# Order of the PE prologue around the first Q/K projections and the output-bias products in the `attn` bank

A Trainium2 kernel in raw Bass, reviewed for correctness before it was run.

## The reference

~~~python
import numpy as np
import jax
import jax.numpy as jnp
def _softmax(x, axis=-1):
    return jax.nn.softmax(x, axis=axis)
def _gelu(x):
    return jax.nn.gelu(x, approximate=True)
def _silu(x):
    return jax.nn.silu(x)
def _sigmoid(x):
    return jax.nn.sigmoid(x)
def _layernorm(x, axis=-1, eps=1e-05):
    m = jnp.mean(x, axis=axis, keepdims=True)
    v = jnp.var(x, axis=axis, keepdims=True)
    return (x - m) / jnp.sqrt(v + eps)
def _scatter_add(tgt, idx, src, axis=0):
    return tgt.at[idx].add(src)
def _segment_sum(src, seg, n):
    return jax.ops.segment_sum(src, seg, n)
kernel_name = 'mk_conv_seq_d1_conv_nhwc128_r2_e515cf'
def setup_inputs(seed: int=0):
    np.random.seed(seed)
    _w = jnp.asarray
    def _rec_inputs():
        import jax
        import jax.numpy as jnp
        _gk = jax.random.key(seed)
        x = -0.0002928 + 1 * jax.random.normal(jax.random.fold_in(_gk, 1), (8, 32, 32, 64), jnp.float32)
        return x
    x = _rec_inputs()
    def _L0_conv_setup():
        import jax, jax.numpy as jnp
        import numpy as np
        GROUPS = 8
        EPS = 1e-05
        def group_norm(x, gamma, beta):
            B, H, W, C = x.shape
            g = GROUPS
            xg = x.reshape(B, H, W, g, C // g)
            mean = jnp.mean(xg, axis=(1, 2, 4), keepdims=True)
            var = jnp.var(xg, axis=(1, 2, 4), keepdims=True)
            xg = (xg - mean) / jnp.sqrt(var + EPS)
            return gamma * xg.reshape(B, H, W, C) + beta
        key = jax.random.key(seed)
        ks = jax.random.split(key, 6)
        B, H, W, C = (8, 32, 32, 64)
        s = 1.0 / np.sqrt(C)
        return {'x': jax.random.normal(ks[0], (B, H, W, C), jnp.float32), 'gamma': jnp.ones((C,), jnp.float32), 'beta': jnp.zeros((C,), jnp.float32), 'wq': jax.random.normal(ks[1], (C, C), jnp.float32) * s, 'bq': jnp.zeros((C,), jnp.float32), 'wk': jax.random.normal(ks[2], (C, C), jnp.float32) * s, 'bk': jnp.zeros((C,), jnp.float32), 'wv': jax.random.normal(ks[3], (C, C), jnp.float32) * s, 'bv': jnp.zeros((C,), jnp.float32), 'wp': jax.random.normal(ks[4], (C, C), jnp.float32) * s, 'bp': jnp.zeros((C,), jnp.float32)}
    _L0_conv_all = _L0_conv_setup()
    _L0_conv_in = {k: v for k, v in _L0_conv_all.items() if k in ('gamma', 'beta', 'wq', 'bq', 'wk', 'bk', 'wv', 'bv', 'wp', 'bp')}
    del _L0_conv_all
    return {'x': x, 'L0_conv_gamma': _L0_conv_in['gamma'], 'L0_conv_beta': _L0_conv_in['beta'], 'L0_conv_wq': _L0_conv_in['wq'], 'L0_conv_bq': _L0_conv_in['bq'], 'L0_conv_wk': _L0_conv_in['wk'], 'L0_conv_bk': _L0_conv_in['bk'], 'L0_conv_wv': _L0_conv_in['wv'], 'L0_conv_bv': _L0_conv_in['bv'], 'L0_conv_wp': _L0_conv_in['wp'], 'L0_conv_bp': _L0_conv_in['bp']}
def reference(x, L0_conv_gamma, L0_conv_beta, L0_conv_wq, L0_conv_bq, L0_conv_wk, L0_conv_bk, L0_conv_wv, L0_conv_bv, L0_conv_wp, L0_conv_bp):
    import jax
    import jax.numpy as jnp
    def _L0_conv_ref(x, gamma, beta, wq, bq, wk, bk, wv, bv, wp, bp):
        import jax, jax.numpy as jnp
        import numpy as np
        GROUPS = 8
        EPS = 1e-05
        def group_norm(x, gamma, beta):
            B, H, W, C = x.shape
            g = GROUPS
            xg = x.reshape(B, H, W, g, C // g)
            mean = jnp.mean(xg, axis=(1, 2, 4), keepdims=True)
            var = jnp.var(xg, axis=(1, 2, 4), keepdims=True)
            xg = (xg - mean) / jnp.sqrt(var + EPS)
            return gamma * xg.reshape(B, H, W, C) + beta
        B, H, W, C = x.shape
        scale = jnp.asarray(C, jnp.float32) ** (-0.5)
        xn = group_norm(x, gamma, beta)
        N = H * W
        xf = xn.reshape(B, N, C)
        q = xf @ wq + bq
        k = xf @ wk + bk
        v = xf @ wv + bv
        attn = jnp.einsum('bnc,bmc->bnm', q, k) * scale
        attn = jax.nn.softmax(attn, axis=-1)
        out = jnp.einsum('bnm,bmc->bnc', attn, v)
        out = out @ wp + bp
        return (xf + out).reshape(B, H, W, C)
    def _gn(v, G=32, eps=1e-05):
        B_, H_, W_, C_ = v.shape
        g = v.reshape(B_, H_, W_, G, C_ // G)
        m = jnp.mean(g, axis=(1, 2, 4), keepdims=True)
        s = jnp.var(g, axis=(1, 2, 4), keepdims=True)
        return ((g - m) / jnp.sqrt(s + eps)).reshape(v.shape)
    def _ln_c(v, eps=1e-06):
        m = jnp.mean(v, axis=-1, keepdims=True)
        s = jnp.var(v, axis=-1, keepdims=True)
        return (v - m) / jnp.sqrt(s + eps)
    def _ln_t(v, eps=1e-05):
        m = jnp.mean(v, axis=-1, keepdims=True)
        s = jnp.var(v, axis=-1, keepdims=True)
        return (v - m) / jnp.sqrt(s + eps)
    def _to_tokens(v):
        B_, H_, W_, C_ = v.shape
        return v.reshape(B_, H_ * W_, C_)
    def _from_tokens(t, like):
        return t.reshape(like.shape)
    x = _L0_conv_ref(x, L0_conv_gamma, L0_conv_beta, L0_conv_wq, L0_conv_bq, L0_conv_wk, L0_conv_bk, L0_conv_wv, L0_conv_bv, L0_conv_wp, L0_conv_bp)
    return x
_drawn_inputs = setup_inputs
def setup_inputs(seed=0):
    import zlib
    import numpy as np
    out = dict(_drawn_inputs(seed))
    spreads = {'L0_conv_gamma': (1.0, 0.2),
     'L0_conv_beta': (0.0, 0.1),
     'L0_conv_bq': (0.0, 0.562),
     'L0_conv_bk': (0.0, 0.8),
     'L0_conv_bv': (0.0, 0.1),
     'L0_conv_bp': (0.0, 0.1)}
    factors = {}
    for name, (base, spread) in spreads.items():
        noise = np.random.default_rng([zlib.crc32(name.encode()), seed]).standard_normal(out[name].shape)
        drawn = base * np.exp(spread * noise) if base else spread * noise
        out[name] = jnp.asarray(drawn.astype(out[name].dtype))
    for name, factor in factors.items():
        out[name] = (out[name] * factor).astype(out[name].dtype)
    return out
~~~

## The kernel before

This version failed with a data race:

~~~text
PsumBankConflict: PSUM bank conflict (core 0): PE WRITE(attn) and the earlier DVE READ(attn) both use PSUM bank 6, partitions 0-31, and nothing orders them: the earlier instruction is DVE instruction #19 and engine PE is only synchronized with DVE instructions through #17. Two engines may not access one 2048-byte PSUM bank within the same 32-partition quadrant at the same time, reads included and whether or not their bytes overlap (here partitions 0-127 on DVE and 0-127 on PE): the bank is one single-ported RAM per partition and the hardware does not arbitrate. On trn2 the NEFF runs to completion and NRT reports TRAINIUM_NC_ERROR_TYPE_PSUM_COLLISION (NRT_EXEC_COMPLETED_WITH_ERR, code 1004), a colliding read can return corrupted data and a colliding Activation or DVE write is mostly dropped; measured for every pairing of a PE write, an Activation read or write and a DVE read or write in one block, clean across quadrants and across banks. Order the two with a semaphore wait, or put them on different banks. (neuron-cc's scheduler fences such pairs, in a pass concourse does not run; Tile serializes the accesses to each PSUM bank.)
Prior Instruction I-788 : DVE TensorTensor out=[dt.float32@bias_k_set:[[1, 128], [1, 1]]] in=[dt.float32@attn_set+65:[[512, 128], [1, 1]], dt.float32@packed_set+515:[[517, 128], [1, 1]]] op=AluOpType.add  update:S[bias_qk_done]++1
[cut]
~~~

~~~python
import numpy as np
import concourse.bass as bass
from concourse import mybir
from contextlib import ExitStack
def attention_block(nc, x, bp, beta, gamma, packed_in, out):
    fp32 = mybir.dt.float32
    fp32r = mybir.dt.float32r
    ALU = mybir.AluOpType
    ACT = mybir.ActivationFunctionType
    AX = mybir.AxisListType
    BATCH, HEIGHT, WIDTH, C = x.shape
    PIXELS = HEIGHT * WIDTH
    P = 128
    T = PIXELS // P
    HALF = PIXELS // 2
    PAIRS = T // 2
    NORM_GROUPS = 8
    WIDTH_OF_GROUP = C // NORM_GROUPS
    DEN_TILES = 4
    ROWS = P // DEN_TILES
    SCALE = float(C) ** -0.5
    EPS = 1e-5
    RING = 3
    SUMS = T - 1
    DMA = 16
    x_nat = x.rearrange("b h w c -> b (h w) c").rearrange("b (p t) c -> b p (t c)", p=P)
    out_nat = out.rearrange("b h w c -> b (h w) c").rearrange("b (p t) c -> b p (t c)", p=P)
    def in_all_partitions(v):
        return v.rearrange("(o c) -> o c", o=1).to_broadcast([P, C])
    ctx = ExitStack()
    with ctx:
        def sb(name, shape, dt=fp32):
            return ctx.enter_context(nc.sbuf_tensor(name, shape, dt))
        def ps(name, shape):
            return ctx.enter_context(nc.psum_tensor(name, shape, fp32))
        def sem(name):
            return ctx.enter_context(nc.semaphore(name))
        packed = sb("packed", [P, packed_in.shape[1]])
        identity = packed[:, 0:P]
        wq2 = packed[:, P:2 * P]
        wk2 = packed[:, 2 * P:3 * P]
        w_v_turned = packed[0:C, 3 * P:3 * P + C]
        w_p = packed[0:C, 3 * P + C:4 * P]
        gamma_col = packed[:, 4 * P:4 * P + 1]
        beta_col = packed[:, 4 * P + 1:4 * P + 2]
        bq_col = packed[:, 4 * P + 2:4 * P + 3]
        bk_col = packed[:, 4 * P + 3:4 * P + 4]
        bv_col = packed[0:C, 4 * P + 4:4 * P + 5]
        wq_hi = sb("wq_hi", [P, P], fp32r)
        wq_lo = sb("wq_lo", [P, P], fp32r)
        wk_hi = sb("wk_hi", [P, P], fp32r)
        wk_lo = sb("wk_lo", [P, P], fp32r)
        w_vp = sb("w_vp", [P, P])
        w_vp_s = [sb(f"w_vp_s{u}", [P, P]) for u in range(2)]
        ones = sb("ones", [P, P])
        average = sb("average", [P, P])
        minus_ones = sb("minus_ones", [P, P])
        guard = sb("guard", [P, P], fp32r)
        minus_half = sb("minus_half", [P, 1 + NORM_GROUPS])
        table_use = sb("table_use", [P, 1])
        beta_wide = sb("beta_wide", [C, P])
        bv_wide = sb("bv_wide", [C, P])
        bias_q = sb("bias_q", [P, 1])
        bias_k = sb("bias_k", [P, 1])
        bp_all = sb("bp_all", [P, C])
        beta_all = sb("beta_all", [P, C])
        gamma_all = sb("gamma_all", [P, C])
        beta_bp = sb("beta_bp", [P, C])
        bias_out = sb("bias_out", [P, C])
        x_in = [sb(f"x_in{z}", [P, T * C]) for z in range(BATCH)]
        values = [sb(f"values{z}", [P, T * C]) for z in range(BATCH)]
        residual = [sb(f"residual{z}", [P, T * C]) for z in range(BATCH)]
        sum1 = sb("sum1", [P, BATCH, NORM_GROUPS])
        sum2 = sb("sum2", [P, BATCH, NORM_GROUPS])
        var_eps = sb("var_eps", [P, BATCH, 1 + NORM_GROUPS])
        rstd = sb("rstd", [P, BATCH, 1 + NORM_GROUPS])
        gain_col = sb("gain_col", [P, BATCH])
        gain_row = sb("gain_row", [P, BATCH, C])
        chunk_max = sb("chunk_max", [P, BATCH, T])
        inv_den = sb("inv_den", [P, BATCH, T])
        squares = sb("squares", [P, T * C])
        sum2_wide = [sb(f"sum2_wide{u}", [P, P]) for u in range(2)]
        scaled = sb("scaled", [P, T * C])
        xn_hi = sb("xn_hi", [P, HALF], fp32r)
        xn_lo = sb("xn_lo", [P, HALF], fp32r)
        q_hi = [sb(f"q_hi{u}", [P, PIXELS], fp32r) for u in range(RING)]
        q_lo = [sb(f"q_lo{u}", [P, PIXELS], fp32r) for u in range(RING)]
        k_hi = [sb(f"k_hi{u}", [P, HALF], fp32r) for u in range(RING)]
        k_lo = [sb(f"k_lo{u}", [P, HALF], fp32r) for u in range(RING)]
        max_T = [sb(f"max_T{u}", [T, P], fp32r) for u in range(2)]
        max_rows = [sb(f"max_rows{u}", [P, PIXELS], fp32r) for u in range(2)]
        probs = [sb(f"probs{i}", [P, PIXELS]) for i in range(T)]
        prob_sum = [sb(f"prob_sum{u}", [P, PIXELS]) for u in range(2)]
        attn_T = [sb(f"attn_T{u}", [P, HALF]) for u in range(2)]
        den_rows = sb("den_rows", [P, PIXELS // DEN_TILES])
        y_out = [sb(f"y_out{u}", [P, T * C]) for u in range(2)]
        scores = [ps(f"scores{u}", [P, PIXELS]) for u in range(2)]
        wide = ps("wide", [P, PIXELS])
        attn = ps("attn", [P, HALF])
        misc = ps("misc", [P, HALF])
        matrices_loaded = sem("matrices_loaded")
        packed_loaded = sem("packed_loaded")
        rows_loaded = sem("rows_loaded")
        x_loaded = [sem(f"x_loaded{z}") for z in range(BATCH)]
        max_placed = sem("max_placed")
        y_stored = sem("y_stored")
        ones_done = sem("ones_done")
        average_done = sem("average_done")
        minus_done = sem("minus_done")
        guard_done = sem("guard_done")
        half_done = sem("half_done")
        zeros_done = sem("zeros_done")
        rows_cleared = sem("rows_cleared")
        wide_done = sem("wide_done")
        w_vp_made = sem("w_vp_made")
        w_vp_done = sem("w_vp_done")
        w_hi_done = sem("w_hi_done")
        w_lo_done = sem("w_lo_done")
        biases_made = sem("biases_made")
        bias_out_made = sem("bias_out_made")
        bias_qk_done = sem("bias_qk_done")
        beta_bp_done = sem("beta_bp_done")
        bias_out_done = sem("bias_out_done")
        sum1_done = sem("sum1_done")
        mean_made = sem("mean_made")
        centred_done = sem("centred_done")
        squares_done = sem("squares_done")
        sum2_done = sem("sum2_done")
        sum2_wide_done = sem("sum2_wide_done")
        var_made = sem("var_made")
        var_eps_done = sem("var_eps_done")
        rstd_done = sem("rstd_done")
        gain_done = sem("gain_done")
        gain_row_done = sem("gain_row_done")
        scaled_done = sem("scaled_done")
        residual_done = sem("residual_done")
        xT_made = sem("xT_made")
        xn_hi_done = sem("xn_hi_done")
        xn_lo_done = sem("xn_lo_done")
        q_made = sem("q_made")
        k_made = sem("k_made")
        q_hi_done = sem("q_hi_done")
        q_lo_done = sem("q_lo_done")
        k_hi_done = sem("k_hi_done")
        k_lo_done = sem("k_lo_done")
        wide_made = sem("wide_made")
        max_done = sem("max_done")
        maxT_made = sem("maxT_made")
        maxT_copied = sem("maxT_copied")
        scores_made = sem("scores_made")
        exp_done = sem("exp_done")
        pv_done = sem("pv_done")
        attn_copied = sem("attn_copied")
        sum_done = sem("sum_done")
        last_sum_done = sem("last_sum_done")
        den_made = sem("den_made")
        den_copied = sem("den_copied")
        den_turned = sem("den_turned")
        inv_done = sem("inv_done")
        w_vp_s_done = sem("w_vp_s_done")
        y_made = sem("y_made")
        y_mul_done = sem("y_mul_done")
        y_done = sem("y_done")
        def pixels(ap):
            return ap.rearrange("p (t c) -> p t c", t=T)
        def by_group(ap):
            return ap.rearrange("p (t g e) -> p g t e", t=T, g=NORM_GROUPS)
        def per_channel(ap):
            return ap.unsqueeze(1).to_broadcast([P, T, C])
        def last(b):
            return b == BATCH - 1
        def exists(b):
            return b < BATCH
        block = ctx.enter_context(nc.Block())
        @block.sync
        def _(sp):
            def load_x(z):
                sp.dma_start(x_in[z][:, :], x_nat[z]).then_inc(x_loaded[z], DMA)
            def place_max(p):
                sp.wait_ge(maxT_copied, p + 1)
                if p == 0:
                    sp.wait_ge(rows_cleared, 2)
                if p >= 2:
                    sp.wait_ge(scores_made, T * (p - 1))
                for row in (0, C):
                    sp.dma_start(max_rows[p % 2][row:row + 1, :].bitcast(fp32).rearrange("o (t q) -> o t q", t=T),
                                 max_T[p % 2][:, :].bitcast(fp32)).then_inc(max_placed, DMA)
            def store(b):
                sp.wait_ge(y_done, b + 1)
                sp.dma_start(out_nat[b], y_out[b % 2][:, :]).then_inc(y_stored, DMA)
            load_x(0)
            for part, loaded in ((slice(0, 3 * P), matrices_loaded), (slice(3 * P, None), packed_loaded)):
                sp.dma_start(packed[:, part], packed_in[:, part]).then_inc(loaded, DMA)
            load_x(1)
            for of, to in ((bp, bp_all), (beta, beta_all), (gamma, gamma_all)):
                sp.dma_start(to[:, :], in_all_partitions(of)).then_inc(rows_loaded, DMA)
            for z in range(2, BATCH):
                load_x(z)
            place_max(0)
            for b in range(BATCH):
                if b > 0:
                    store(b - 1)
                if exists(b + 1):
                    place_max(b + 1)
            store(BATCH - 1)
            sp.wait_ge(y_stored, DMA * BATCH)
        @block.gpsimd
        def _(pool):
            def rstd_of(s):
                pool.wait_ge(var_eps_done, s + 1)
                nc.gpsimd.tensor_tensor(rstd[:, s, :], var_eps[:, s, :], minus_half[:, :],
                                        ALU.pow).then_inc(rstd_done, 1)
            def gain_row_of(s):
                if s == 0:
                    pool.wait_ge(rows_loaded, 3 * DMA)
                pool.wait_ge(rstd_done, s + 1)
                nc.gpsimd.tensor_tensor(
                    gain_row[:, s, :].rearrange("p (g e) -> p g e", g=NORM_GROUPS),
                    rstd[:, s, 1:].unsqueeze(2).to_broadcast([P, NORM_GROUPS, WIDTH_OF_GROUP]),
                    gamma_all[:, :].rearrange("p (g e) -> p g e", g=NORM_GROUPS), ALU.mult).then_inc(gain_row_done, 1)
            def scale(s):
                pool.wait_ge(gain_row_done, s + 1)
                pool.wait_ge(centred_done, s + 1)
                if s > 0:
                    pool.wait_ge(residual_done, s)
                nc.gpsimd.tensor_tensor(pixels(scaled[:, :]), pixels(values[s][:, :]), per_channel(gain_row[:, s, :]),
                                        ALU.mult).then_inc(scaled_done, 1)
            def add_bias_out(s):
                if s == 0:
                    pool.wait_ge(bias_out_done, 1)
                pool.wait_ge(scaled_done, s + 1)
                nc.gpsimd.tensor_tensor(pixels(residual[s][:, :]), pixels(scaled[:, :]), per_channel(bias_out[:, :]),
                                        ALU.add).then_inc(residual_done, 1)
            def sum_probs(b, i):
                pool.wait_ge(exp_done, T * b + i + 1)
                if i == 1:
                    if b >= 2:
                        pool.wait_ge(den_made, b - 1)
                    so_far = probs[0]
                else:
                    pool.wait_ge(sum_done, SUMS * b + i - 1)
                    so_far = prob_sum[b % 2]
                nc.gpsimd.tensor_tensor(prob_sum[b % 2][:, :], so_far[:, :], probs[i][:, :],
                                        ALU.add).then_inc(sum_done, 1)
            nc.gpsimd.memset(minus_half[:, :], -0.5).then_inc(half_done, 1)
            for u in range(2):
                nc.gpsimd.memset(max_rows[u][:, :].bitcast(fp32), 0.0).then_inc(rows_cleared, 1)
            pool.wait_ge(half_done, 1)
            rstd_of(0)
            gain_row_of(0)
            scale(0)
            rstd_of(1)
            add_bias_out(0)
            gain_row_of(1)
            scale(1)
            add_bias_out(1)
            for b in range(BATCH - 1):
                s = b + 2
                sum_probs(b, 1)
                sum_probs(b, 2)
                if exists(s):
                    rstd_of(s)
                sum_probs(b, 3)
                if exists(s):
                    gain_row_of(s)
                sum_probs(b, 4)
                if exists(s):
                    scale(s)
                sum_probs(b, 5)
                if exists(s):
                    add_bias_out(s)
                sum_probs(b, 6)
                sum_probs(b, 7)
        @block.scalar
        def _(act):
            def square(s):
                act.wait_ge(centred_done, s + 1)
                if s > 0:
                    act.wait_ge(sum2_done, s)
                nc.scalar.activation(squares[:, :], values[s][:, :], ACT.Square).then_inc(squares_done, 1)
            def widen_sum2(s):
                act.wait_ge(sum2_done, s + 1)
                if s >= 2:
                    act.wait_ge(var_made, s - 1)
                nc.scalar.copy(
                    sum2_wide[s % 2][:, :].rearrange("p (h g e) -> p h g e", h=2, g=NORM_GROUPS),
                    sum2[:, s, :].unsqueeze(1).unsqueeze(3).to_broadcast([P, 2, NORM_GROUPS, WIDTH_OF_GROUP]),
                ).then_inc(sum2_wide_done, 1)
            def gain_of(s):
                act.wait_ge(rstd_done, s + 1)
                nc.scalar.activation(gain_col[:, s:s + 1], rstd[:, s, 0:1], ACT.Identity,
                                     scale=gamma_col).then_inc(gain_done, 1)
            def round_xn(s, turned):
                act.wait_ge(xT_made, s + 1)
                act.wait_ge(gain_done, s + 1)
                if s > 0:
                    act.wait_ge(q_made, s)
                    act.wait_ge(k_made, s)
                nc.scalar.activation(xn_hi[:, :], turned, ACT.Identity,
                                     scale=gain_col[:, s:s + 1]).then_inc(xn_hi_done, 1)
            def round_q(s, made_in):
                act.wait_ge(q_made, s + 1)
                if s == 0:
                    act.wait_ge(bias_qk_done, 2)
                if s >= RING:
                    act.wait_ge(scores_made, T * (s - RING + 1))
                for x_half in range(2):
                    half = slice(x_half * HALF, (x_half + 1) * HALF)
                    nc.scalar.activation(q_hi[s % RING][:, half], made_in[:, half], ACT.Identity,
                                         bias=bias_q[:, 0:1]).then_inc(q_hi_done, 1)
            def round_k(s):
                act.wait_ge(k_made, s + 1)
                nc.scalar.activation(k_hi[s % RING][:, :], misc[:, :], ACT.Identity,
                                     bias=bias_k[:, 0:1]).then_inc(k_hi_done, 1)
            def exp_tile(b, i):
                act.wait_ge(scores_made, T * b + i + 1)
                if b > 0:
                    act.wait_ge(pv_done, T * (b - 1) + i + 1)
                    act.wait_ge(sum_done, SUMS * (b - 1) + max(i, 1))
                nc.scalar.activation(probs[i][:, :], scores[i % 2][:, :], ACT.Exp, scale=SCALE).then_inc(exp_done, 1)
            def copy_attn(b):
                act.wait_ge(pv_done, T * b + T)
                if b >= 2:
                    act.wait_ge(y_made, b - 1)
                nc.scalar.copy(attn_T[b % 2][:, :], attn[:, :]).then_inc(attn_copied, 1)
            act.wait_ge(ones_done, 1)
            nc.scalar.activation(table_use[:, :], ones[:, 0:1], ACT.Exp)
            square(0)
            widen_sum2(0)
            act.wait_ge(packed_loaded, DMA)
            gain_of(0)
            round_xn(0, wide[:, 0:HALF])
            round_q(0, scores[1])
            round_k(0)
            square(1)
            widen_sum2(1)
            gain_of(1)
            round_xn(1, scores[1][:, 0:HALF])
            round_q(1, wide)
            round_k(1)
            for b in range(BATCH):
                s = b + 2
                if b > 0:
                    copy_attn(b - 1)
                if exists(s):
                    square(s)
                exp_tile(b, 0)
                if exists(s):
                    widen_sum2(s)
                for i in range(1, 5):
                    exp_tile(b, i)
                if exists(s):
                    gain_of(s)
                for i in range(5, T):
                    exp_tile(b, i)
                if exists(s):
                    round_xn(s, misc[:, :])
                    round_q(s, wide)
                    round_k(s)
            copy_attn(BATCH - 1)
        @block.vector
        def _(dve):
            def group_sums(z):
                dve.wait_ge(x_loaded[z], DMA)
                nc.vector.reduce_sum(sum1[:, z, :], by_group(x_in[z][:, :]), AX.XY).then_inc(sum1_done, 1)
            def centre(z, means):
                dve.wait_ge(mean_made, z + 1)
                mean = means.unsqueeze(1).unsqueeze(3).to_broadcast([P, T, NORM_GROUPS, WIDTH_OF_GROUP])
                nc.vector.tensor_tensor(
                    values[z][:, :].rearrange("p (t g e) -> p t g e", t=T, g=NORM_GROUPS),
                    x_in[z][:, :].rearrange("p (t g e) -> p t g e", t=T, g=NORM_GROUPS),
                    mean, ALU.subtract).then_inc(centred_done, 1)
            def square_sums(s):
                dve.wait_ge(squares_done, s + 1)
                nc.vector.reduce_sum(sum2[:, s, :], by_group(squares[:, :]), AX.XY).then_inc(sum2_done, 1)
            def add_eps(s, variances):
                dve.wait_ge(var_made, s + 1)
                nc.vector.tensor_scalar(var_eps[:, s, :], variances, EPS, None, ALU.add).then_inc(var_eps_done, 1)
            def split_xn(s, turned):
                dve.wait_ge(xn_hi_done, s + 1)
                if s > 0:
                    dve.wait_ge(q_made, s)
                    dve.wait_ge(k_made, s)
                nc.vector.scalar_tensor_tensor(xn_lo[:, :], turned, gain_col[:, s:s + 1], xn_hi[:, :].bitcast(fp32),
                                               ALU.mult, ALU.subtract).then_inc(xn_lo_done, 1)
            def split_q(s, made_in):
                if s >= RING:
                    dve.wait_ge(scores_made, T * (s - RING + 1))
                for x_half in range(2):
                    half = slice(x_half * HALF, (x_half + 1) * HALF)
                    dve.wait_ge(q_hi_done, 2 * s + x_half + 1)
                    nc.vector.scalar_tensor_tensor(q_lo[s % RING][:, half], made_in[:, half], bias_q[:, 0:1],
                                                   q_hi[s % RING][:, half].bitcast(fp32), ALU.add,
                                                   ALU.subtract).then_inc(q_lo_done, 1)
            def split_k(s):
                dve.wait_ge(k_hi_done, s + 1)
                nc.vector.scalar_tensor_tensor(k_lo[s % RING][:, :], misc[:, :], bias_k[:, 0:1],
                                               k_hi[s % RING][:, :].bitcast(fp32), ALU.add,
                                               ALU.subtract).then_inc(k_lo_done, 1)
            def reduce_chunk(p, j, made_in):
                dve.wait_ge(wide_made, T * p + j + 1)
                nc.vector.reduce_max(chunk_max[:, p, j:j + 1], made_in[:, :], AX.X).then_inc(max_done, 1)
            def copy_maxT(p, made_in):
                dve.wait_ge(maxT_made, p + 1)
                if p >= 2:
                    dve.wait_ge(max_placed, 2 * DMA * (p - 1))
                nc.vector.tensor_copy(max_T[p % 2][:, :], made_in[0:T, 0:P]).then_inc(maxT_copied, 1)
            def copy_den(b):
                dve.wait_ge(den_made, b + 1)
                nc.vector.tensor_copy(den_rows[:, :], misc[:, 0:PIXELS // DEN_TILES]).then_inc(den_copied, 1)
            def invert(b):
                dve.wait_ge(den_turned, b + 1)
                turned = misc[:, 0:2 * P:ROWS].rearrange("p (k a c) -> p k a c", k=2, a=2)
                nc.vector.reciprocal(inv_den[:, b, :].rearrange("p (c k a) -> p k a c", c=2, k=2),
                                     turned).then_inc(inv_done, 1)
            def scale_w_vp(b):
                if b >= 2:
                    dve.wait_ge(y_made, b - 1)
                if b == 0:
                    dve.wait_ge(gain_done, 1)
                    dve.wait_ge(w_vp_done, 2)
                nc.vector.tensor_scalar(w_vp_s[b % 2][:, :], w_vp[:, :], gain_col[:, b:b + 1], None,
                                        ALU.mult).then_inc(w_vp_s_done, 1)
            def divide(b):
                dve.wait_ge(y_made, b + 1)
                dve.wait_ge(inv_done, b + 1)
                nc.vector.tensor_tensor(pixels(misc[:, :]), pixels(misc[:, :]),
                                        inv_den[:, b, :].unsqueeze(2).to_broadcast([P, T, C]),
                                        ALU.mult).then_inc(y_mul_done, 1)
            def finish(b):
                dve.wait_ge(y_mul_done, b + 1)
                dve.wait_ge(residual_done, b + 1)
                if b >= 2:
                    dve.wait_ge(y_stored, DMA * (b - 1))
                nc.vector.tensor_tensor(y_out[b % 2][:, :], misc[:, :], residual[b][:, :],
                                        ALU.add).then_inc(y_done, 1)
            def sum_last(b, i):
                dve.wait_ge(exp_done, T * b + i + 1)
                if i == 1:
                    dve.wait_ge(den_made, b - 1)
                    so_far = probs[0]
                else:
                    dve.wait_ge(last_sum_done, i - 1)
                    so_far = prob_sum[b % 2]
                nc.vector.tensor_tensor(prob_sum[b % 2][:, :], so_far[:, :], probs[i][:, :],
                                        ALU.add).then_inc(last_sum_done, 1)
            nc.vector.memset(average[:, :], 1.0 / (PIXELS * WIDTH_OF_GROUP)).then_inc(average_done, 1)
            nc.vector.memset(ones[:, :], 1.0).then_inc(ones_done, 1)
            nc.vector.memset(minus_ones[:, :], -1.0).then_inc(minus_done, 1)
            nc.vector.memset(w_vp[:, :], 0.0).then_inc(zeros_done, 1)
            dve.wait_ge(minus_done, 1)
            nc.vector.tensor_copy(guard[:, :], minus_ones[:, :]).then_inc(guard_done, 1)
            group_sums(0)
            centre(0, misc[:, 0:NORM_GROUPS])
            dve.wait_ge(matrices_loaded, DMA)
            nc.vector.tensor_copy(wq_hi[:, :], wq2).then_inc(w_hi_done, 1)
            nc.vector.tensor_copy(wk_hi[:, :], wk2).then_inc(w_hi_done, 1)
            square_sums(0)
            add_eps(0, misc[:, 0:1 + NORM_GROUPS])
            dve.wait_ge(w_hi_done, 2)
            nc.vector.tensor_tensor(wq_lo[:, :], wq2, wq_hi[:, :].bitcast(fp32), ALU.subtract).then_inc(w_lo_done, 1)
            nc.vector.tensor_tensor(wk_lo[:, :], wk2, wk_hi[:, :].bitcast(fp32), ALU.subtract).then_inc(w_lo_done, 1)
            dve.wait_ge(packed_loaded, DMA)
            nc.vector.tensor_copy(beta_wide[:, :], beta_col[0:C, :].to_broadcast([C, P])).then_inc(wide_done, 1)
            nc.vector.tensor_copy(bv_wide[:, :], bv_col.to_broadcast([C, P])).then_inc(wide_done, 1)
            dve.wait_ge(w_vp_made, 1)
            dve.wait_ge(zeros_done, 1)
            for rows in (slice(0, C), slice(C, P)):
                nc.vector.tensor_copy(w_vp[rows, rows], attn[rows, 0:C]).then_inc(w_vp_done, 1)
            dve.wait_ge(biases_made, 1)
            nc.vector.tensor_tensor(bias_q[:, :], attn[:, C:C + 1], bq_col, ALU.add).then_inc(bias_qk_done, 1)
            nc.vector.tensor_tensor(bias_k[:, :], attn[:, C + 1:C + 2], bk_col, ALU.add).then_inc(bias_qk_done, 1)
            split_xn(0, wide[:, 0:HALF])
            group_sums(1)
            dve.wait_ge(bias_qk_done, 2)
            split_q(0, scores[1])
            split_k(0)
            reduce_chunk(0, 0, wide)
            reduce_chunk(0, 1, scores[0])
            dve.wait_ge(rows_loaded, 3 * DMA)
            nc.vector.tensor_tensor(beta_bp[:, :], beta_all[:, :], bp_all[:, :], ALU.add).then_inc(beta_bp_done, 1)
            centre(1, misc[:, 0:NORM_GROUPS])
            reduce_chunk(0, 2, wide)
            reduce_chunk(0, 3, scores[0])
            dve.wait_ge(beta_bp_done, 1)
            dve.wait_ge(bias_out_made, 1)
            nc.vector.tensor_tensor(bias_out[:, :], attn[:, P:P + C], beta_bp[:, :],
                                    ALU.add).then_inc(bias_out_done, 1)
            square_sums(1)
            reduce_chunk(0, 4, wide)
            reduce_chunk(0, 5, scores[0])
            add_eps(1, misc[:, 0:1 + NORM_GROUPS])
            reduce_chunk(0, 6, wide)
            reduce_chunk(0, 7, scores[0])
            copy_maxT(0, misc)
            split_xn(1, scores[1][:, 0:HALF])
            split_q(1, wide)
            split_k(1)
            group_sums(2)
            centre(2, misc[:, 0:NORM_GROUPS])
            for b in range(BATCH):
                p, s, z = b + 1, b + 2, b + 3
                if last(b):
                    copy_den(b - 1)
                    sum_last(b, 1)
                    invert(b - 1)
                    scale_w_vp(b - 1)
                    sum_last(b, 2)
                    divide(b - 1)
                    sum_last(b, 3)
                    finish(b - 1)
                    for i in range(4, T):
                        sum_last(b, i)
                    break
                reduce_chunk(p, 0, wide)
                if exists(s):
                    square_sums(s)
                reduce_chunk(p, 1, wide)
                reduce_chunk(p, 2, wide)
                if exists(s):
                    add_eps(s, misc[:, 0:1 + NORM_GROUPS])
                if b > 0:
                    copy_den(b - 1)
                reduce_chunk(p, 3, wide)
                reduce_chunk(p, 4, wide)
                if b > 0:
                    invert(b - 1)
                    scale_w_vp(b - 1)
                reduce_chunk(p, 5, wide)
                if b > 0:
                    divide(b - 1)
                reduce_chunk(p, 6, wide)
                if b > 0:
                    finish(b - 1)
                reduce_chunk(p, 7, wide)
                if exists(s):
                    split_xn(s, misc[:, :])
                copy_maxT(p, misc)
                if exists(z):
                    group_sums(z)
                if exists(s):
                    split_q(s, wide)
                    split_k(s)
                if exists(z):
                    centre(z, misc[:, 0:NORM_GROUPS])
            copy_den(BATCH - 1)
            invert(BATCH - 1)
            scale_w_vp(BATCH - 1)
            divide(BATCH - 1)
            finish(BATCH - 1)
        @block.tensor
        def _(pe):
            def group_means(z):
                pe.wait_ge(sum1_done, z + 1)
                nc.tensor.matmul(misc[:, 0:NORM_GROUPS], average[:, :], sum1[:, z, :], start=True,
                                 stop=True).then_inc(mean_made, 1)
            def group_variances(s):
                pe.wait_ge(sum2_wide_done, s + 1)
                nc.tensor.matmul(misc[:, 0:1], sum2_wide[s % 2][:, :], average[:, 0:1], start=True, stop=True)
                nc.tensor.matmul(misc[:, 1:1 + NORM_GROUPS], average[:, :], sum2[:, s, :], start=True,
                                 stop=True).then_inc(var_made, 1)
            def transpose_x(s, to):
                pe.wait_ge(centred_done, s + 1)
                for tt in range(PAIRS):
                    turned = nc.tensor.transpose(to[:, tt * P:(tt + 1) * P], values[s][:, tt * P:(tt + 1) * P],
                                                 identity)
                turned.then_inc(xT_made, 1)
            def project_q(s, to):
                pe.wait_ge(xn_lo_done, s + 1)
                for w, xn, first, final in ((wq_hi, xn_hi, True, False), (wq_lo, xn_hi, False, False),
                                            (wq_hi, xn_lo, False, True)):
                    for x_half in range(2):
                        rows, half = slice(x_half * C, (x_half + 1) * C), slice(x_half * HALF, (x_half + 1) * HALF)
                        product = nc.tensor.matmul(to[:, half], w[rows, :], xn[rows, :], start=first, stop=final)
                product.then_inc(q_made, 1)
            def project_k(s):
                pe.wait_ge(xn_lo_done, s + 1)
                nc.tensor.matmul(misc[:, :], wk_hi[:, :], xn_hi[:, :], start=True, stop=False)
                nc.tensor.matmul(misc[:, :], wk_lo[:, :], xn_hi[:, :], start=False, stop=False)
                nc.tensor.matmul(misc[:, :], wk_hi[:, :], xn_lo[:, :], start=False, stop=True).then_inc(k_made, 1)
            def max_chunk(p, j, to):
                chunk = slice(j * P, (j + 1) * P)
                for r in range(2):
                    rows, half = slice(r * C, (r + 1) * C), slice(r * HALF, (r + 1) * HALF)
                    product = nc.tensor.matmul(to[:, half], q_hi[p % RING][rows, chunk], k_hi[p % RING][rows, :],
                                               start=True, stop=True)
                product.then_inc(wide_made, 1)
            def next_max_chunk(p, j):
                if not exists(p):
                    return
                if j == 0:
                    pe.wait_ge(q_lo_done, 2 * p + 2)
                    pe.wait_ge(k_hi_done, p + 1)
                else:
                    pe.wait_ge(max_done, T * p + j)
                max_chunk(p, j, wide)
            def transpose_max(p):
                pe.wait_ge(max_done, T * p + T)
                nc.tensor.matmul(misc[0:T, 0:P], chunk_max[:, p, :], identity, start=True,
                                 stop=True).then_inc(maxT_made, 1)
            def score_tile(b, i):
                tt, flip = divmod(i, 2)
                u, tile = b % RING, slice(tt * P, (tt + 1) * P)
                if i == 0:
                    pe.wait_ge(q_lo_done, 2 * b + 2)
                    pe.wait_ge(k_lo_done, b + 1)
                    pe.wait_ge(max_placed, 2 * DMA * (b + 1))
                if T * b + i >= 2:
                    pe.wait_ge(exp_done, T * b + i - 1)
                for step in range(4):
                    for x_half in range(2):
                        r = x_half ^ flip
                        rows, half = slice(r * C, (r + 1) * C), slice(x_half * HALF, (x_half + 1) * HALF)
                        keys = (k_hi[u][rows, tile], k_lo[u][rows, tile], k_hi[u][rows, tile], guard[rows, :])[step]
                        queries = (q_hi[u], q_hi[u], q_lo[u], max_rows[b % 2])[step]
                        product = nc.tensor.matmul(scores[flip][:, half], keys, queries[rows, half],
                                                   start=(step == 0), stop=(step == 3))
                product.then_inc(scores_made, 1)
            def weigh_values(b, i):
                tt, flip = divmod(i, 2)
                pe.wait_ge(exp_done, T * b + i + 1)
                if i == 0 and b > 0:
                    pe.wait_ge(attn_copied, b)
                for x_half in range(2):
                    t = 2 * tt + (x_half ^ flip)
                    product = nc.tensor.matmul(attn[x_half * C:(x_half + 1) * C, :], values[b][:, t * C:(t + 1) * C],
                                               probs[i][:, x_half * HALF:(x_half + 1) * HALF], start=(i == 0),
                                               stop=(i == T - 1), skip_group_check=True)
                product.then_inc(pv_done, 1)
            def denominators(b):
                if last(b):
                    pe.wait_ge(last_sum_done, SUMS)
                else:
                    pe.wait_ge(sum_done, SUMS * (b + 1))
                n = PIXELS // DEN_TILES
                for g in range(DEN_TILES):
                    product = nc.tensor.matmul(misc[g * ROWS:(g + 1) * ROWS, 0:n], ones[:, 0:ROWS],
                                               prob_sum[b % 2][:, g * n:(g + 1) * n], start=True, stop=True)
                product.then_inc(den_made, 1)
            def turn_denominators(b):
                pe.wait_ge(den_copied, b + 1)
                for k in range(2):
                    turned = nc.tensor.transpose(misc[:, k * P:(k + 1) * P], den_rows[:, k * P:(k + 1) * P], identity)
                turned.then_inc(den_turned, 1)
            def project_outcome(b):
                pe.wait_ge(attn_copied, b + 1)
                pe.wait_ge(w_vp_s_done, b + 1)
                pe.wait_ge(inv_done, b + 1)
                for tt in range(PAIRS):
                    product = nc.tensor.matmul(misc[:, tt * P:(tt + 1) * P], attn_T[b % 2][:, tt * P:(tt + 1) * P],
                                               w_vp_s[b % 2][:, :], start=True, stop=True)
                product.then_inc(y_made, 1)
            def keep_warm(to, products):
                for _ in range(products):
                    nc.tensor.matmul(to[:, 0:P], ones[:, :], ones[:, :], start=True, stop=True)
            pe.wait_ge(ones_done, 1)
            keep_warm(scores[0], 6)
            pe.wait_ge(average_done, 1)
            group_means(0)
            pe.wait_ge(matrices_loaded, DMA)
            transpose_x(0, wide)
            pe.wait_ge(packed_loaded, DMA)
            for rows in (slice(0, C), slice(C, P)):
                product = nc.tensor.matmul(attn[rows, 0:C], w_v_turned, w_p, start=True, stop=True)
            product.then_inc(w_vp_made, 1)
            nc.tensor.matmul(attn[:, C:C + 1], wq2[0:C, :], beta_col[0:C, :], start=True, stop=True)
            nc.tensor.matmul(attn[:, C + 1:C + 2], wk2, beta_col, start=True, stop=True).then_inc(biases_made, 1)
            keep_warm(scores[0], 3)
            group_variances(0)
            keep_warm(scores[0], 4)
            pe.wait_ge(wide_done, 2)
            pe.wait_ge(w_vp_done, 2)
            nc.tensor.matmul(attn[:, P:P + C], beta_wide[:, :], w_vp[0:C, 0:C], start=True, stop=False)
            nc.tensor.matmul(attn[:, P:P + C], bv_wide[:, :], w_p, start=False, stop=True).then_inc(bias_out_made, 1)
            pe.wait_ge(w_lo_done, 2)
            project_q(0, scores[1])
            pe.wait_ge(var_eps_done, 1)
            project_k(0)
            pe.wait_ge(q_hi_done, 2)
            pe.wait_ge(k_hi_done, 1)
            max_chunk(0, 0, wide)
            max_chunk(0, 1, scores[0])
            pe.wait_ge(k_lo_done, 1)
            group_means(1)
            pe.wait_ge(max_done, 1)
            max_chunk(0, 2, wide)
            pe.wait_ge(max_done, 2)
            max_chunk(0, 3, scores[0])
            pe.wait_ge(q_lo_done, 2)
            transpose_x(1, scores[1])
            pe.wait_ge(max_done, 3)
            max_chunk(0, 4, wide)
            pe.wait_ge(max_done, 4)
            max_chunk(0, 5, scores[0])
            group_variances(1)
            pe.wait_ge(max_done, 5)
            max_chunk(0, 6, wide)
            pe.wait_ge(max_done, 6)
            max_chunk(0, 7, scores[0])
            pe.wait_ge(var_eps_done, 2)
            transpose_max(0)
            project_q(1, wide)
            pe.wait_ge(maxT_copied, 1)
            project_k(1)
            pe.wait_ge(k_hi_done, 2)
            pe.wait_ge(k_lo_done, 2)
            group_means(2)
            pe.wait_ge(guard_done, 1)
            pe.wait_ge(bias_out_done, 1)
            for b in range(BATCH):
                p, s, z = b + 1, b + 2, b + 3
                next_max_chunk(p, 0)
                score_tile(b, 0)
                score_tile(b, 1)
                next_max_chunk(p, 1)
                score_tile(b, 2)
                score_tile(b, 3)
                next_max_chunk(p, 2)
                if exists(s):
                    group_variances(s)
                if b > 0:
                    if exists(s):
                        pe.wait_ge(var_eps_done, s + 1)
                    else:
                        pe.wait_ge(maxT_copied, min(p, BATCH))
                        pe.wait_ge(k_hi_done, BATCH)
                        pe.wait_ge(k_lo_done, BATCH)
                    denominators(b - 1)
                weigh_values(b, 0)
                weigh_values(b, 1)
                next_max_chunk(p, 3)
                score_tile(b, 4)
                score_tile(b, 5)
                next_max_chunk(p, 4)
                if b > 0:
                    turn_denominators(b - 1)
                weigh_values(b, 2)
                weigh_values(b, 3)
                if b > 0:
                    project_outcome(b - 1)
                next_max_chunk(p, 5)
                score_tile(b, 6)
                next_max_chunk(p, 6)
                score_tile(b, 7)
                if exists(s):
                    if b > 0:
                        pe.wait_ge(y_done, b)
                    else:
                        pe.wait_ge(var_eps_done, s + 1)
                    transpose_x(s, misc)
                next_max_chunk(p, 7)
                weigh_values(b, 4)
                weigh_values(b, 5)
                if exists(p):
                    if exists(s):
                        pe.wait_ge(xn_lo_done, s + 1)
                    else:
                        pe.wait_ge(y_done, b)
                    transpose_max(p)
                if exists(s):
                    project_q(s, wide)
                    pe.wait_ge(maxT_copied, p + 1)
                    project_k(s)
                weigh_values(b, 6)
                weigh_values(b, 7)
                if exists(z):
                    pe.wait_ge(k_hi_done, s + 1)
                    pe.wait_ge(k_lo_done, s + 1)
                    group_means(z)
            pe.wait_ge(y_done, BATCH - 1)
            denominators(BATCH - 1)
            turn_denominators(BATCH - 1)
            project_outcome(BATCH - 1)
def kernel(**inputs):
    import numpy as _np
    import concourse.bacc as _bacc
    from concourse import mybir as _mybir
    from concourse.bass_utils import run_bass_kernel_spmd as _run
    nc = _bacc.Bacc("TRN2", target_bir_lowering=False, num_devices=1)
    of = {name.removeprefix("L0_conv_"): _np.ascontiguousarray(a) for name, a in inputs.items()}
    channels = of["x"].shape[-1]
    identity = _np.eye(2 * channels, dtype=_np.float32)
    wq_four = _np.concatenate([_np.concatenate([of["wq"], of["wq"]], axis=1)] * 2)
    nothing = _np.zeros_like(of["wk"])
    wk_blocks = _np.concatenate([_np.concatenate([of["wk"], nothing], axis=1),
                                 _np.concatenate([nothing, of["wk"]], axis=1)])
    turned = _np.concatenate([of["wv"].T, of["wp"]], axis=1)
    columns = [_np.concatenate([of[name], of[name]])[:, None] for name in ("gamma", "beta", "bq", "bk", "bv")]
    of["packed"] = _np.concatenate([identity, wq_four, wk_blocks, _np.concatenate([turned, turned])] + columns, axis=1)
    arrays, args = {}, []
    for name in ("x", "bp", "beta", "gamma", "packed"):
        arrays[f"in_{name}_dram"] = of[name]
        args.append(nc.dram_tensor(f"in_{name}_dram", of[name].shape, _mybir.dt.from_np(of[name].dtype),
                                   kind="ExternalInput").ap())
    shape = of["x"].shape
    out = nc.dram_tensor("out_0_dram", shape, _mybir.dt.float32, kind="ExternalOutput").ap()
    attention_block(nc, *args, out)
    r = _run(nc, [arrays], core_ids=[0])
    return r.results[0]["out_0_dram"]
~~~

## The change

The kernel runs group norm, single-head attention and the output projection for eight images in raw Bass, with hand-placed semaphores and all eight PSUM banks in use. The change moves the first image's Q and K projections ahead of the two products that build the output bias. It also makes PE wait for both query/key bias additions before it writes the `attn` bank again. This orders the PE writes after the DVE reads of that bank, and ACT and DVE can start rounding Q and K earlier.

~~~diff
--- before.py
+++ after.py
@@ -667,16 +667,17 @@
             nc.tensor.matmul(attn[:, C + 1:C + 2], wk2, beta_col, start=True, stop=True).then_inc(biases_made, 1)
             keep_warm(scores[0], 3)
             group_variances(0)
             keep_warm(scores[0], 4)
+            pe.wait_ge(w_lo_done, 2)
+            project_q(0, scores[1])
+            pe.wait_ge(var_eps_done, 1)
+            project_k(0)
+            pe.wait_ge(bias_qk_done, 2)
             pe.wait_ge(wide_done, 2)
             pe.wait_ge(w_vp_done, 2)
             nc.tensor.matmul(attn[:, P:P + C], beta_wide[:, :], w_vp[0:C, 0:C], start=True, stop=False)
             nc.tensor.matmul(attn[:, P:P + C], bv_wide[:, :], w_p, start=False, stop=True).then_inc(bias_out_made, 1)
-            pe.wait_ge(w_lo_done, 2)
-            project_q(0, scores[1])
-            pe.wait_ge(var_eps_done, 1)
-            project_k(0)
             pe.wait_ge(q_hi_done, 2)
             pe.wait_ge(k_hi_done, 1)
             max_chunk(0, 0, wide)
             max_chunk(0, 1, scores[0])
~~~

## The check

The check is the build for the chip, then a run in the instruction-level simulator with its race detector on. The run must end, and the outputs must be finite and agree with the reference within bounds. The ways it can end:

A. it passes
B. a data race: two accesses to the same memory (SBUF, PSUM or DRAM) that nothing orders, a PSUM bank conflict among them
C. a semaphore race: a wait that different increments can meet, or an increment or clear that is not ordered with a wait and can change what the wait sees
D. deadlock or hang: instructions wait on each other for ever, whether the build finds the cycle, the simulator stops, or the run times out
E. NaN or inf turns up in an output or on the way
F. wrong values: finite, but they differ from the reference by more than the check allows
G. a read of memory that was never written or still holds another tile's data, or an access out of bounds
H. the build refuses the kernel: no space, an operand or instruction that the hardware rules do not allow, or a check of the builder such as low-precision accumulation
I. the chip stops the program with an error

## The review, before the run

**The reported conflict (bank 6, `attn`).**
- DVE reads this bank in four instructions before the bias-out products: two `w_vp` copies (#16, #17), then `bias_q` and `bias_k` (#18, #19).
- The old wait, `w_vp_done` at 2, covered only #17. `pe.wait_ge(bias_qk_done, 2)` now covers #19.
- `project_q(0, ...)` already waits for `xn_lo_done` 1, which is DVE #20, so the order holds twice.
- The PE writes of `attn[:, C]` and `attn[:, C+1]` come after `w_vp_made`, while DVE #16, of PE's semaphores, waits only for `w_vp_made`. However, `add_eps(0)` earlier on DVE waits for `var_made` 1, which PE raises after those writes.
- The next reader is `bias_out`, which waits for `bias_out_made`. PE waits for `bias_out_done` before `weigh_values(0, 0)`. Later, `attn_copied` guards each batch.

**Deadlock from the move.**
- `project_q(0)` needs `xn_lo_done` 1. DVE gets there through `w_vp_made`, `biases_made`, and `xn_hi_done` from ACT.
- All PE work behind these (`group_means(0)`, `transpose_x(0)`, the `w_vp` products, both bias products, `group_variances(0)`) precedes the moved block.
- Nothing DVE does before `split_xn(0)` needs `bias_out_made`. Its wait comes after `reduce_chunk(0, 3)`, and PE issues the bias products before `max_chunk(0, 0)`. No cycle.

**Other banks in the prologue.**
- `misc`: `project_k(0)` follows `var_eps_done` 1. `group_means(1)` follows `k_hi_done` 1 and `k_lo_done` 1. `group_variances(1)` follows `centred_done` 2. `transpose_max(0)` follows `var_eps_done` 2. `project_k(1)` follows `maxT_copied` 1. Safe.
- `scores[1]`: `transpose_x(1)` follows `q_lo_done` 2. `score_tile(0, 1)` comes after `xn_lo_done` 2. Safe.
- `wide`: `max_chunk(0, 0)` comes after `xn_lo_done` 1. Later chunks and `project_q(1)` follow `max_done`. Safe.
- `round_q` and `split_q` overlap only on different halves, hence different banks.

**Loop, `misc` bank.**
- For b = 1..5 the order is variances, `var_eps_done`, denominators, `den_copied`, turn, `inv_done`, outcome, `y_done` b, transpose, `xn_lo_done`, max transpose, `maxT_copied`, `project_k`, and, while z exists, `k_hi_done`/`k_lo_done`. Means follow while z exists.
- At b = 6 the else branch waits for `maxT_copied` 7 and K counts of 8. At b = 7 it waits for `maxT_copied` 8. The tail waits for `y_done` 7.

**Counts.**
- `sum_done` reaches 7·7 = 49, and `denominators(6)` waits for 49. The last batch uses `last_sum_done` 7.
- `q_lo_done` rises by 2 per image and PE waits for 2b+2.
- `max_placed` rises by 32 per placement. Placement p+1 is issued only after PE has passed the wait for placement p, so increments do not mix.

**SBUF reuse.** The Q/K ring of 3 is guarded by `scores_made` T·(s−2). `probs` is guarded by `pv_done` and `sum_done`, `prob_sum` by `den_made`, and `max_T` by `max_placed`. `xn_hi` and `xn_lo` are guarded by `q_made` and `k_made`.

**Accumulation and numerics.**
- The moved bias group starts with `start=True`, and no other `attn` group is open. The two halves of `attn` in `weigh_values` lie in separate quadrants, which the Trainium skill's page "PSUM — Partial Sum Buffer" treats as independent.
- The denominator index gives chunk = 4a+2c+k, so t = 4c+2k+a, matching `"p (c k a)"`. The bias algebra (beta·wv·wp + bv·wp + beta + bp) matches the reference.
- `w_vp`, `max_rows` and `den_rows` are fully written before use. Operand shapes do not change, and the earlier version built.

**Least trusted: `y_stored`.**
- `finish(2)` waits for 16 while stores 0 and 1 may both be outstanding on the SP queue. No wait separates them, so in principle store 1's increments could help meet that wait.
- The Trainium skill's page "DMA: Bandwidth & Descriptors" warns against exactly this sharing.
- In time, the stores are about one batch apart and share one queue. This code is also untouched by the change. Whether the detector accepts queue order is the one point no line of code closes.

Chances: A 78%, B 6%, C 8%, D 2%, E 1%, F 3%, G 1%, H 1%, I 0%.

Forecast: A.

## The result

The version failed with a semaphore race.

~~~text
SemaphoreRace: DVE (I-1009) waits for semaphore $112 y_stored >= 16, which can be met by SP (I-73) (incremented it to 16) and also by SP (I-79) (incremented it to 32): on hardware the wait may pass after either.
~~~

## The repair

A later version passed the same check. Against the failing version:

~~~diff
--- before.py
+++ after.py
@@ -102,8 +102,8 @@
         packed_loaded = sem("packed_loaded")
         rows_loaded = sem("rows_loaded")
         x_loaded = [sem(f"x_loaded{z}") for z in range(BATCH)]
-        max_placed = sem("max_placed")
-        y_stored = sem("y_stored")
+        max_placed = [sem(f"max_placed{u}") for u in range(2)]
+        y_stored = [sem(f"y_stored{u}") for u in range(2)]
         ones_done = sem("ones_done")
         average_done = sem("average_done")
         minus_done = sem("minus_done")
@@ -184,10 +184,10 @@
                     sp.wait_ge(scores_made, T * (p - 1))
                 for row in (0, C):
                     sp.dma_start(max_rows[p % 2][row:row + 1, :].bitcast(fp32).rearrange("o (t q) -> o t q", t=T),
-                                 max_T[p % 2][:, :].bitcast(fp32)).then_inc(max_placed, DMA)
+                                 max_T[p % 2][:, :].bitcast(fp32)).then_inc(max_placed[p % 2], DMA)
             def store(b):
                 sp.wait_ge(y_done, b + 1)
-                sp.dma_start(out_nat[b], y_out[b % 2][:, :]).then_inc(y_stored, DMA)
+                sp.dma_start(out_nat[b], y_out[b % 2][:, :]).then_inc(y_stored[b % 2], DMA)
             load_x(0)
             for part, loaded in ((slice(0, 3 * P), matrices_loaded), (slice(3 * P, None), packed_loaded)):
                 sp.dma_start(packed[:, part], packed_in[:, part]).then_inc(loaded, DMA)
@@ -203,7 +203,8 @@
                 if exists(b + 1):
                     place_max(b + 1)
             store(BATCH - 1)
-            sp.wait_ge(y_stored, DMA * BATCH)
+            for u in range(2):
+                sp.wait_ge(y_stored[u], DMA * (BATCH // 2))
         @block.gpsimd
         def _(pool):
             def rstd_of(s):
@@ -403,7 +404,7 @@
             def copy_maxT(p, made_in):
                 dve.wait_ge(maxT_made, p + 1)
                 if p >= 2:
-                    dve.wait_ge(max_placed, 2 * DMA * (p - 1))
+                    dve.wait_ge(max_placed[p % 2], 2 * DMA * (p // 2))
                 nc.vector.tensor_copy(max_T[p % 2][:, :], made_in[0:T, 0:P]).then_inc(maxT_copied, 1)
             def copy_den(b):
                 dve.wait_ge(den_made, b + 1)
@@ -431,7 +432,7 @@
                 dve.wait_ge(y_mul_done, b + 1)
                 dve.wait_ge(residual_done, b + 1)
                 if b >= 2:
-                    dve.wait_ge(y_stored, DMA * (b - 1))
+                    dve.wait_ge(y_stored[b % 2], DMA * (b // 2))
                 nc.vector.tensor_tensor(y_out[b % 2][:, :], misc[:, :], residual[b][:, :],
                                         ALU.add).then_inc(y_done, 1)
             def sum_last(b, i):
@@ -604,7 +605,7 @@
                 if i == 0:
                     pe.wait_ge(q_lo_done, 2 * b + 2)
                     pe.wait_ge(k_lo_done, b + 1)
-                    pe.wait_ge(max_placed, 2 * DMA * (b + 1))
+                    pe.wait_ge(max_placed[b % 2], 2 * DMA * (b // 2 + 1))
                 if T * b + i >= 2:
                     pe.wait_ge(exp_done, T * b + i - 1)
                 for step in range(4):
~~~

## Why

**The fault.** `y_stored` is one semaphore for all eight stores. `store(b)` adds 16 to it:

`sp.dma_start(out_nat[b], y_out[b % 2][:, :]).then_inc(y_stored, DMA)`

`finish(b)` uses it before writing the same buffer again: `dve.wait_ge(y_stored, DMA * (b - 1))`, for `b >= 2`. The threshold 16 occurs only at b = 2, so the reported wait belongs to `finish(2)`. It must mean "store 0 has finished reading `y_out[0]`".

**What SP has issued by then.** From `store(0)`, SP's order is:
- the DMA of `store(0)`;
- `place_max(2)`, which is two waits and two DMAs;
- `store(1)`, which is one wait and one DMA.

That puts the DMA of `store(1)` six instructions after the DMA of `store(0)`, which matches I-73 and I-79. The waits are on `maxT_copied`, `scores_made` and `y_done`. None is on `y_stored`, whose only wait on SP is the last line of the block.

`store(1)` needs `y_done` 2, raised by `finish(1)`. That call skips its `y_stored` wait because b < 2. On DVE, `finish(1)` precedes `finish(2)`, so both stores may be outstanding when `finish(2)` waits.

With 32 increments possible and a threshold of 16, the wait does not say which store supplied them. This is the tool's sentence: met by the increment to 16 and also by the increment to 32. Later trips have the same gap: `finish(3)` waits for 32 while store 2 may already be issued.

**Relation to the change.** No edited line touches `y_stored`. The earlier version stopped at a PSUM conflict in the prologue, before any store had been reached in code order. This run reports the store semaphore instead of that conflict.

**The repair.** These lines remove the fault:
- `y_stored = [sem(f"y_stored{u}") for u in range(2)]`
- `.then_inc(y_stored[b % 2], DMA)`
- `dve.wait_ge(y_stored[b % 2], DMA * (b // 2))`

`finish(2)` now waits for 16 on `y_stored[0]`. Only store 0 can supply that, because store 2 needs `y_done` 3, which `finish(2)` itself raises. The same holds for every later b: `store(b)` is issued only after `finish(b)` has waited for all earlier stores of its parity. One store at most is in flight per semaphore, so this is a cure and not a silencing.

The final loop waits for 16 · 4 = 64 on each semaphore. It only follows the split.

**The `max_placed` lines.** They are not needed for the reported fault. By the code, placement p+1 needs `maxT_copied` p+2. That comes after `transpose_max(p + 1)`, which PE issues after `score_tile(p, 0)` has waited for placement p in full. Placements therefore already ran one at a time.

The evidence does not settle whether the checker would have objected to `max_placed` as well. No run with the `y_stored` lines alone is shown.

## On a chip

It could do harm on a chip. The Trainium skill's page "DMA: Bandwidth & Descriptors" says each participating DMA engine posts its own +1, and that two DMAs in flight on one semaphore can fill a count before the earlier one has landed. `finish(2)` could then overwrite `y_out[0]` while store 0 still reads it; by the code the stores lie about one batch apart, so this would probably be rare, and no chip run is shown.

## The review in hindsight

The review named the cause exactly and chose another letter. Under "Least trusted" it wrote that "store 1's increments could help meet that wait", then gave C 8% and forecast A.

The step that went wrong is: "In time, the stores are about one batch apart and share one queue. This code is also untouched by the change." Three things were assumed there.
- Distance in time was taken as reassurance, though it orders nothing.
- A shared queue was treated as possible order, although the DMA page it had just named says completion is not FIFO per issuing engine.
- That the code was untouched was taken as reassurance, although the earlier run had stopped at a conflict in the prologue and so showed nothing about the stores.

The review had already used the right test on `max_placed`: the next placement is issued only after PE has waited for the previous one, "so increments do not mix". The same test on `y_stored` fails at once. `store(1)` waits only for `y_done` 2, and `finish(1)` skips its `y_stored` wait.

Its account of the reordered prologue fits the run, which no longer reports the `attn` conflict.

## What to carry to other kernels

For every semaphore that several DMAs raise, check that a wait on DMA n passes before DMA n+1 is issued, or that the wait asks for the sum of everything that can have been issued before it passes. With a double buffer and a wait that lags by two, a single counter fails this test unless some other wait holds the next DMA back, as PE's wait does for `max_placed`; one semaphore per buffer slot passes it where each DMA of a slot is issued only after the wait for that slot's previous DMA. For such a wait, order of issue on one queue and distance in time do not count as order. After a run that stopped early, treat the code behind the stop as untested, even where the change leaves it alone.
